# Rescheduling of the last item's feed-forward tail across the Pool, Scalar, Vector and Tensor engines

A Trainium2 kernel in raw Bass, reviewed for correctness before it was run.

## The reference

~~~python
import numpy as np
import jax
import jax.numpy as jnp
def _softmax(x, axis=-1):
    return jax.nn.softmax(x, axis=axis)
def _gelu(x):
    return jax.nn.gelu(x, approximate=True)
def _silu(x):
    return jax.nn.silu(x)
def _sigmoid(x):
    return jax.nn.sigmoid(x)
def _layernorm(x, axis=-1, eps=1e-05):
    m = jnp.mean(x, axis=axis, keepdims=True)
    v = jnp.var(x, axis=axis, keepdims=True)
    return (x - m) / jnp.sqrt(v + eps)
def _scatter_add(tgt, idx, src, axis=0):
    return tgt.at[idx].add(src)
def _segment_sum(src, seg, n):
    return jax.ops.segment_sum(src, seg, n)
kernel_name = 'mk_adaln_ffn_d1_seqx_r4_10e621'
def setup_inputs(seed: int=0):
    np.random.seed(seed)
    _w = jnp.asarray
    def _rec_inputs():
        import jax
        import jax.numpy as jnp
        _rk = jax.random.key(seed)
        x = -7.109e-05 + 0.9999 * jax.random.normal(jax.random.fold_in(_rk, 1), (8, 256, 1024), jnp.float32)
        _lenS = 256 - jax.random.randint(jax.random.fold_in(_rk, 7), (8,), 0, max(1, 256 // 4) + 1, jnp.int32)
        _lenS2 = 256 - jax.random.randint(jax.random.fold_in(_rk, 8), (8,), 0, max(1, 256 // 4) + 1, jnp.int32)
        itok_B_1_14 = jax.random.randint(jax.random.fold_in(_rk, 11), (8,), 1, 15, jnp.int32)
        return (x, itok_B_1_14)
    x, itok_B_1_14 = _rec_inputs()
    def _L0_cond_setup():
        import jax, jax.numpy as jnp
        import numpy as np
        B, S, D_IN = (8, 512, 1024)
        A, D_OUT = (16, 1024)
        key = jax.random.key(seed)
        k1, k2, k3 = jax.random.split(key, 3)
        x = jax.random.normal(k1, (B, S, D_IN), dtype=jnp.float32)
        weight = jax.random.normal(k2, (A, D_OUT, D_IN), dtype=jnp.float32) * 0.02
        adapter_ids = jax.random.randint(k3, (B,), 0, A, dtype=jnp.int64)
        return {'x': x, 'weight': weight, 'adapter_ids': adapter_ids}
    _L0_cond_all = _L0_cond_setup()
    _L0_cond_in = {k: v for k, v in _L0_cond_all.items() if k in ('weight',)}
    del _L0_cond_all
    def _L0_ffn_setup():
        import jax, jax.numpy as jnp
        import numpy as np
        EPS = 1e-05
        QMAX = 127.0
        def _fake_quant_lastdim(x):
            s = jnp.max(jnp.abs(x), axis=-1, keepdims=True) / QMAX
            s = jnp.maximum(s, 1e-08)
            q = jnp.clip(jnp.round(x / s), -QMAX, QMAX) * s
            return q
        def _dyn_quant_linear(x, w, b):
            xq = _fake_quant_lastdim(x)
            wq = _fake_quant_lastdim(w)
            return jnp.einsum('bti,oi->bto', xq, wq) + b
        def _layernorm(x, gamma, beta):
            mu = jnp.mean(x, axis=-1, keepdims=True)
            var = jnp.mean(jnp.square(x - mu), axis=-1, keepdims=True)
            return (x - mu) * jax.lax.rsqrt(var + EPS) * gamma + beta
        key = jax.random.key(seed)
        k1, k2, k3, k4, k5 = jax.random.split(key, 5)
        B, T, INTER, LLM = (8, 64, 1024, 1024)
        return {'vit_embeds': jax.random.normal(k1, (B, T, INTER), jnp.float32), 'gamma': jnp.ones((INTER,), jnp.float32), 'beta': jnp.zeros((INTER,), jnp.float32), 'w1': jax.random.normal(k2, (LLM, INTER), jnp.float32) * 0.02, 'b1': jax.random.normal(k3, (LLM,), jnp.float32) * 0.02, 'w3': jax.random.normal(k4, (LLM, LLM), jnp.float32) * 0.02, 'b3': jax.random.normal(k5, (LLM,), jnp.float32) * 0.02}
    _L0_ffn_all = _L0_ffn_setup()
    _L0_ffn_in = {k: v for k, v in _L0_ffn_all.items() if k in ('gamma', 'beta', 'w1', 'b1', 'w3', 'b3')}
    del _L0_ffn_all
    return {'x': x, 'itok_B_1_14': itok_B_1_14, 'L0_cond_weight': _L0_cond_in['weight'], 'L0_ffn_gamma': _L0_ffn_in['gamma'], 'L0_ffn_beta': _L0_ffn_in['beta'], 'L0_ffn_w1': _L0_ffn_in['w1'], 'L0_ffn_b1': _L0_ffn_in['b1'], 'L0_ffn_w3': _L0_ffn_in['w3'], 'L0_ffn_b3': _L0_ffn_in['b3']}
def reference(x, itok_B_1_14, L0_cond_weight, L0_ffn_gamma, L0_ffn_beta, L0_ffn_w1, L0_ffn_b1, L0_ffn_w3, L0_ffn_b3):
    import jax
    import jax.numpy as jnp
    def _L0_cond_ref(x, weight, adapter_ids):
        import jax, jax.numpy as jnp
        import numpy as np
        B, S, D_IN = (8, 512, 1024)
        A, D_OUT = (16, 1024)
        w = weight[adapter_ids]
        return jnp.einsum('bij,bkj->bik', x, w)
    def _L0_ffn_ref(vit_embeds, gamma, beta, w1, b1, w3, b3):
        import jax, jax.numpy as jnp
        import numpy as np
        EPS = 1e-05
        QMAX = 127.0
        def _fake_quant_lastdim(x):
            s = jnp.max(jnp.abs(x), axis=-1, keepdims=True) / QMAX
            s = jnp.maximum(s, 1e-08)
            q = jnp.clip(jnp.round(x / s), -QMAX, QMAX) * s
            return q
        def _dyn_quant_linear(x, w, b):
            xq = _fake_quant_lastdim(x)
            wq = _fake_quant_lastdim(w)
            return jnp.einsum('bti,oi->bto', xq, wq) + b
        def _layernorm(x, gamma, beta):
            mu = jnp.mean(x, axis=-1, keepdims=True)
            var = jnp.mean(jnp.square(x - mu), axis=-1, keepdims=True)
            return (x - mu) * jax.lax.rsqrt(var + EPS) * gamma + beta
        h = _layernorm(vit_embeds, gamma, beta)
        h = _dyn_quant_linear(h, w1, b1)
        h = jax.nn.gelu(h, approximate=False)
        h = _dyn_quant_linear(h, w3, b3)
        return h
    x = x + _L0_ffn_ref(_L0_cond_ref(x, L0_cond_weight, itok_B_1_14), L0_ffn_gamma, L0_ffn_beta, L0_ffn_w1, L0_ffn_b1, L0_ffn_w3, L0_ffn_b3)
    return x
_drawn_inputs = setup_inputs
def setup_inputs(seed=0):
    import zlib
    import numpy as np
    out = dict(_drawn_inputs(seed))
    spreads = {'L0_ffn_gamma': (1.0, 0.2), 'L0_ffn_beta': (0.0, 0.31)}
    factors = {'L0_ffn_b1': 6.731, 'L0_ffn_b3': 2.972}
    for name, (base, spread) in spreads.items():
        noise = np.random.default_rng([zlib.crc32(name.encode()), seed]).standard_normal(out[name].shape)
        drawn = base * np.exp(spread * noise) if base else spread * noise
        out[name] = jnp.asarray(drawn.astype(out[name].dtype))
    for name, factor in factors.items():
        out[name] = (out[name] * factor).astype(out[name].dtype)
    return out
~~~

## The kernel before

This version passed the check below.

Parts that the change does not touch are left out, as marked.

~~~python
from contextlib import ExitStack
import concourse.bass as bass
from concourse import mybir
F32 = mybir.dt.float32
F32R = mybir.dt.float32r
BF16 = mybir.dt.bfloat16
I16 = mybir.dt.int16
I32 = mybir.dt.int32
ALU = mybir.AluOpType
ACT = mybir.ActivationFunctionType
AX_X = mybir.AxisListType.X
P = 128
BLK = 32
BANK = 512
EPS = 1e-5
QMAX = 127.0
SMIN = 1e-8
MAGIC = 12582912.0
def adaln_ffn_kernel(nc, x, ids, weight, gamma, beta, w1, b1, w3, b3, out):
    B, S, D = x.shape
    N_ADAPTERS = weight.shape[0]
    TT = S // P
    KH = D // BANK
    CH = 2
    UNITS = KH * CH
    CB = D // P
    CU = CB // CH
    NQ = P // BLK
    JX = D // NQ
    JQ = JX // CH
    KB = BANK // BLK
    RT = D // P
    PREP = 2 * RT
    PARTS = (range(0, 4), range(4, 8), range(8, 10), range(10, 12), range(12, 14), range(14, 16))
    VECTOR_TILE = 12
    WORK_BANKS = 4
    HALVES = 2
    RB = BANK // P
    assert (TT, KH, UNITS) == (2, 2, 4) and CB * S == CU * BANK
    with ExitStack() as ctx:
        def sb(name, shape, dtype):
            return ctx.enter_context(nc.sbuf_tensor(name, shape, dtype))
        def psum(name, shape):
            return ctx.enter_context(nc.psum_tensor(name, shape, F32))
        def sem(name):
            return ctx.enter_context(nc.semaphore(name))
# ... lines 47 to 127 left out
        h_rounded = sem("h_rounded")
        h_transposed = sem("h_transposed")
        h_t_ready = sem("h_t_ready")
        ffn1_done = sem("ffn1_done")
        ffn1_scaled = sem("ffn1_scaled")
        ffn1_biased = sem("ffn1_biased")
# ... lines 134 to 137 left out
        g_rounded = sem("g_rounded")
        g_transposed = sem("g_transposed")
        g_t_ready = sem("g_t_ready")
        ffn2_done = sem("ffn2_done")
        ffn2_scaled = sem("ffn2_scaled")
        out_scaled = sem("out_scaled")
        out_ready = sem("out_ready")
        wq_max_ready = sem("wq_max_ready")
        wq_scale_ready = sem("wq_scale_ready")
        wq_inv_ready = sem("wq_inv_ready")
        wq_rounded = [sem(f"wq_rounded{part}") for part in range(len(PARTS))]
        wq_transposed = sem("wq_transposed")
        wq_ready = sem("wq_ready")
        wq_ready_last = sem("wq_ready_last")
        rows_ready = sem("rows_ready")
        last_gamma_done = sem("last_gamma_done")
        last_biased = sem("last_biased")
        last_gelu_done = sem("last_gelu_done")
        g_half_max_ready = sem("g_half_max_ready")
        last_rounded = sem("last_rounded")
        last_scaled = sem("last_scaled")
        last_out_ready = sem("last_out_ready")
        diag_ready = sem("diag_ready")
        scale_row_done = sem("scale_row_done")
        scale_row_ready = sem("scale_row_ready")
        def is_first(b):
            return isinstance(b, int) and b == 0
        def wait_past(eng, semaphore, count):
            if not (isinstance(count, int) and count <= 0):
                eng.wait_ge(semaphore, count)
        def unit_count(b, u):
            return UNITS * (b - 1) + u + 1
        x_first = o
        w_first = [w_nat[:, n].rearrange("p kb j -> p (kb j)").rearrange("p (rb j) -> p rb j", j=BANK)
                   for n in range(2)]
        def first_step(k):
            item, half = divmod(k, HALVES)
            blocks = slice(2 * half, 2 * half + 2)
            banks = (work_ps[:, blocks], y_ps[:, half], work_ps[:, blocks],
                     (y_ps[:, 1], work_ps[:, 2:4])[half], (y_ps[:, 0], work_ps[:, 0:2])[half])[item]
            if item > 0:
                return banks, w_hi[:, item - 1, blocks], w_lo[:, item - 1, blocks]
            columns = slice(CU * half, CU * (half + 1))
            return banks.rearrange("p b k -> p (b k)").rearrange("p (c s) -> p c s", s=S), x_hi[:, columns], x_lo[:, columns]
        x_nat = w_nat[:, 0].rearrange("p kb j -> p (kb j)").rearrange("p (sb j) -> p sb j", j=JX)
        x_nat_1 = a[:].rearrange("p t (k j) -> p (t k) j", j=JX)
        x_t = w_t[:, 0].rearrange("p c k -> p (c k)").rearrange("p (c s) -> p c s", s=S)
        x_t_1 = x_res[:].rearrange("p t (c s) -> p (t c) s", s=S)
        def is_second(b):
            return isinstance(b, int) and b == 1
        def wait_unit_used(eng, b, u):
            if u % CH == CH - 1:
# ... lines 190 to 305 left out
        def _(pool):
            def normalisers(b):
                mean, variance = (mean_var[:, :, k:k + 1].rearrange("p t o -> p (t o)") for k in (0, 1))
                pool.wait_ge(mean_var_ready, TT * (b + 1))
                pool.tensor_tensor(var_eps[:], variance, eps[:], ALU.add).then_inc(var_eps_ready, 1)
                pool.tensor_tensor(minus_mean[:], mean, minus_one[:], ALU.mult).then_inc(minus_mean_ready, 1)
                pool.wait_ge(var_eps_ready, b + 1)
                wait_past(pool, normed, TT * b)
                pool.tensor_tensor(rstd[:], var_eps[:], minus_half[:], ALU.pow).then_inc(rstd_ready, 1)
                pool.wait_ge(minus_mean_ready, b + 1)
                pool.wait_ge(rstd_ready, b + 1)
                pool.tensor_tensor(shift[:], minus_mean[:], rstd[:], ALU.mult).then_inc(shift_ready, 1)
            def scale_and_shift(f):
                for t in range(TT):
                    n = TT * f + t + 1
                    pool.wait_ge(normed, n)
                    pool.tensor_tensor(y[:, t, :], y[:, t, :], gamma_row, ALU.mult).then_inc(gamma_done, 1)
                    pool.wait_ge(gamma_done, n)
                    pool.tensor_tensor(y[:, t, :], y[:, t, :], beta_row, ALU.add).then_inc(h_ready, 1)
            def finish(f):
                for t in range(TT):
# ... lines 327 to 331 left out
                    pool.wait_ge(x_b3_ready, n)
                    pool.tensor_tensor(o[:, t, :], o[:, t, :], x_res[:, t, :], ALU.add).then_inc(out_ready, 1)
            def residual(f):
                pool.wait_ge(x_res_loaded, 16 * (f + 1))
                for t in range(TT):
                    pool.tensor_tensor(x_res[:, t, :], x_res[:, t, :], b3_row, ALU.add).then_inc(x_b3_ready, 1)
            def add_b1(f):
                for t in range(TT):
                    pool.wait_ge(ffn1_scaled, KH * (TT * f + t + 1))
                    pool.tensor_tensor(a[:, t, :], a[:, t, :], b1_row, ALU.add).then_inc(ffn1_biased, 1)
            def round_prep(part):
                pool.wait_ge(wq_inv_ready, part + 1)
                for i in PARTS[part]:
                    pool.tensor_scalar(prep_slot[i], prep_slot[i], wq_inv[:, i:i + 1], magic[:],
                                       ALU.mult, ALU.add).then_inc(wq_rounded[part], 1)
            def diagonal(n):
                pool.wait_ge(wq_scale_ready, (2, len(PARTS))[n])
                if n == 1:
                    pool.wait_ge(wq_transposed, PREP - 1)
                pool.tensor_tensor(diag[n].rearrange("p (i k) -> p i k", k=P),
                                   ident[:].unsqueeze(1).broadcast_to([P, RT, P]),
                                   wq_scale[:, RT * n:RT * (n + 1)].unsqueeze(2).broadcast_to([P, RT, P]),
                                   ALU.mult).then_inc(diag_ready, 1)
            def iteration(b):
                scale_and_shift(b - 1)
                if is_second(b):
                    diagonal(1)
                if not isinstance(b, int) or 2 <= b:
                    finish(b - 2)
                add_b1(b - 1)
# ... lines 362 to 368 left out
            pool.memset(minus_one[:], -1.0).then_inc(consts_ready, 1)
            pool.memset(eps[:], EPS).then_inc(consts_ready, 1)
            pool.wait_ge(consts_zeroed, 2)
            for eye in (ident, ident_16):
                pool.affine_select(out=eye[:], in_=eye[:], compare_op=ALU.not_equal, fill=1.0, base=0,
                                   pattern=[[-1, P]], channel_multiplier=1).then_inc(consts_ready, 1)
            pool.wait_ge(consts_ready, 7)
            pool.wait_ge(rows_loaded, 64)
            for k in range(4):
                pool.partition_broadcast(rows[:, k], rows_1[k]).then_inc(rows_ready, 1)
            diagonal(0)
            round_prep(2)
            round_prep(3)
            normalisers(0)
            iteration(1)
            with pool.Fori(2, B - 1) as b:
                iteration(b)
            iteration(B - 1)
            finish(B - 2)
            residual(B - 1)
        @block.scalar
        def _(act):
            def split_w(b, u):
                act.wait_ge(w_transposed, unit_count(b, u))
                wait_unit_used(act, b - 1, u)
                act.activation(w_hi[:, u], w_t[:, u % 2], ACT.Copy).then_inc(w_hi_ready, 1)
            def split_first(k):
                banks, hi, lo = first_step(k)
                act.wait_ge(first_transposed, k + 1)
                act.activation(hi, banks, ACT.Copy).then_inc(first_hi_ready, 1)
            def split_x(b, ch):
                half = slice(CU * ch, CU * (ch + 1))
                act.wait_ge(x_transposed, b)
                if ch == 0:
                    act.wait_ge(w_used, KH * b)
                else:
                    act.wait_ge(y_done, UNITS * b)
                act.activation(x_hi[:, half], (x_t_1 if is_second(b) else x_t)[:, half], ACT.Copy
                               ).then_inc(x_hi_ready, 1)
            def copy_y(b, kh):
                for t in range(TT):
                    act.wait_ge(y_done, UNITS * b + TT * kh + t + 1)
                    if kh == 0:
                        wait_past(act, h_transposed, TT * (b - 1) + t + 1)
                    act.activation(y[:, t, kh * BANK:(kh + 1) * BANK], y_ps[:, kh, t, :], ACT.Copy
                                   ).then_inc(y_copied, 1)
            def normalise(b, tiles=range(TT)):
                for t in tiles:
                    act.wait_ge(shift_ready, b + 1)
                    act.wait_ge(y_copied, UNITS * b + TT * (KH - 1) + t + 1)
                    act.activation(y[:, t, :], y[:, t, :], ACT.Identity, scale=rstd[:, t:t + 1],
                                   bias=shift[:, t:t + 1]).then_inc(normed, 1)
            def round_h(f, t):
                act.wait_ge(h_inv_ready, TT * f + t + 1)
                act.activation(y[:, t, :], y[:, t, :], ACT.Identity, scale=h_inv[:, t:t + 1], bias=magic[:]
                               ).then_inc(h_rounded, 1)
            def round_g(f, t):
                act.wait_ge(g_inv_ready, TT * f + t + 1)
                act.activation(a[:, t, :], a[:, t, :], ACT.Identity, scale=g_inv[:, t:t + 1], bias=magic[:]
                               ).then_inc(g_rounded, 1)
            def take_h(f, t):
                act.wait_ge(h_transposed, TT * f + t + 1)
                wait_past(act, ffn2_done, KH * (TT * (f - 1) + t + 1))
                act.activation(q_t[:, t], transposed(t, I16), ACT.Copy
                               ).then_inc(h_t_ready, 1)
            def take_g(f, t):
                act.wait_ge(g_transposed, TT * f + t + 1)
                act.wait_ge(ffn1_done, KH * (TT * f + t + 1))
                act.activation(q_t[:, t], transposed(t, I16), ACT.Copy
                               ).then_inc(g_t_ready, 1)
            def gelu(f, t):
                act.wait_ge(ffn1_biased, TT * f + t + 1)
                act.activation(a[:, t, :], a[:, t, :], ACT.Gelu).then_inc(g_ready, 1)
            def scale_ffn2(f, t):
                act.wait_ge(ffn2_done, KH * (TT * f + t + 1))
                wait_past(act, stored[t], 16 * f)
                act.activation(o[:, t, :].rearrange("p (h k) -> p h k", k=BANK), y_ps[:, t], ACT.Identity,
# ... lines 446 to 451 left out
            def take_prep(tiles):
                for i in tiles:
                    act.wait_ge(wq_transposed, i + 1)
                    act.activation(w_q[i // RT][:, :, (i % RT) * P:(i % RT + 1) * P], transposed(i % WORK_BANKS, I16), ACT.Copy).then_inc(wq_ready, 1)
            def take_scale_row(n):
                act.wait_ge(scale_row_done, n + 1)
                act.activation(w_scale_row[:, n, :].rearrange("p (h k) -> p h k", k=BANK), y_ps[:, 1 - n], ACT.Copy
                               ).then_inc(scale_row_ready, 1)
            def second_iteration():
# ... lines 461 to 472 left out
                split_w(2, 0)
                take_g(0, 0)
                round_g(0, 1)
                copy_y(1, 1)
                take_g(0, 1)
                split_x(2, 0)
                split_x(2, 1)
                scale_ffn2(0, 0)
                normalise(1)
                split_w(2, 1)
                scale_ffn2(0, 1)
            def iteration(b):
                last = isinstance(b, int) and b == B - 1
                f = b - 1
                round_h(f, 0)
                split_w(b, 2)
                take_h(f, 0)
                round_h(f, 1)
                take_h(f, 1)
                copy_y(b, 0)
                split_w(b, 3)
                gelu(f, 0)
                gelu(f, 1)
                round_g(f, 0)
                if not last:
                    split_w(b + 1, 0)
                round_g(f, 1)
                take_g(f, 0)
                copy_y(b, 1)
                take_g(f, 1)
                if not last:
                    split_w(b + 1, 1)
                if not last:
                    normalise(b, (0,))
                    split_x(b + 1, 0)
                scale_ffn2(f, 0)
                if not last:
                    normalise(b, (1,))
                    split_x(b + 1, 1)
                scale_ffn2(f, 1)
            def last_ffn():
                def gelu_half(t, half):
                    part = a[:, t, half * BANK:(half + 1) * BANK]
                    act.wait_ge(last_biased, KH * t + half + 1)
                    act.activation(part, part, ACT.Gelu).then_inc(last_gelu_done, 1)
                f = B - 1
                for t in range(TT):
                    take_h(f, t)
                for half in range(KH):
                    gelu_half(0, half)
                round_g(f, 0)
                gelu_half(1, 0)
                take_g(f, 0)
                gelu_half(1, 1)
                take_g(f, 1)
            act.wait_ge(consts_ready, 7)
            act.activation(act_warm[:], magic[:], ACT.Gelu).then_inc(act_warmed, 1)
            for k in range(HALVES * 3):
                split_first(k)
            for k in range(HALVES * 3, HALVES * 4):
                split_first(k)
            round_prep(0)
            act.wait_ge(rows_ready, 4)
            copy_y(0, 0)
            take_prep(PARTS[0])
            for k in range(HALVES * 4, HALVES * 5):
                split_first(k)
            round_prep(1)
            take_prep(PARTS[1][:2])
            split_w(1, 0)
            split_x(1, 0)
            copy_y(0, 1)
            split_x(1, 1)
            take_prep(PARTS[1][2:])
            split_w(1, 1)
            take_prep(PARTS[2])
            normalise(0)
            take_prep(PARTS[3])
            second_iteration()
# ... lines 552 to 556 left out
        def _(dve):
# ... lines 558 to 570 left out
            def low_first(k):
                banks, hi, lo = first_step(k)
                dve.wait_ge(first_hi_ready, k + 1)
                dve.tensor_tensor(lo, banks, hi.bitcast(F32), ALU.subtract).then_inc(first_lo_ready, 1)
            def transpose_x(b):
                dve.wait_ge(x_loaded, 16 * NQ * b)
                second = is_second(b)
                if not second:
                    dve.wait_ge(w_lo_ready, unit_count(b, 0))
                else:
                    dve.wait_ge(wq_transposed, 2 * TT)
                dst, src = (x_t_1, x_nat_1) if second else (x_t, x_nat)
                dve.transpose(dst.rearrange("p c (sb s) -> p sb c s", s=BLK),
                              src.rearrange("p sb (c r) -> p sb c r", r=BLK)).then_inc(x_transposed, 1)
            def low_x(b, ch):
                half = slice(CU * ch, CU * (ch + 1))
                dve.wait_ge(x_hi_ready, HALVES * (b - 1) + ch + 1)
                dve.tensor_tensor(x_lo[:, half], (x_t_1 if is_second(b) else x_t)[:, half],
                                  x_hi[:, half].bitcast(F32), ALU.subtract).then_inc(x_lo_ready, 1)
            def statistics(b, kh):
                for t in range(TT):
                    dve.wait_ge(y_copied, UNITS * b + TT * kh + t + 1)
                    if kh == 0:
                        wait_past(dve, mean_var_ready, TT * (b - 1) + t + 1)
                    dve.bn_stats(stats[:, t, kh, :], y[:, t, kh * BANK:(kh + 1) * BANK]).then_inc(y_stats, 1)
            def mean_and_variance(b):
                dve.wait_ge(consts_ready, 7)
                dve.wait_ge(y_stats, UNITS * b + UNITS)
                wait_past(dve, shift_ready, b)
                for t in range(TT):
                    dve.bn_aggr(mean_var[:, t, :], stats[:, t].rearrange("p h s -> p (h s)")
                                ).then_inc(mean_var_ready, 1)
            def scales(maximum, scale, inverse, n, max_n, max_ready, scale_ready, inv_ready):
                dve.wait_ge(max_ready, max_n)
                dve.tensor_scalar(scale, maximum, 1.0 / QMAX, SMIN, ALU.mult, ALU.max).then_inc(scale_ready, 1)
                dve.wait_ge(scale_ready, n)
                dve.reciprocal(inverse, scale).then_inc(inv_ready, 1)
            def scales_h(f, t):
                dve.wait_ge(h_ready, TT * f + t + 1)
                dve.tensor_reduce(h_max[:, t:t + 1], y[:, t, :], AX_X, ALU.max, apply_absolute_value=True
                                  ).then_inc(h_max_ready, 1)
                n = TT * f + t + 1
                scales(h_max[:, t:t + 1], h_scale[:, t:t + 1], h_inv[:, t:t + 1], n, n,
                       h_max_ready, h_scale_ready, h_inv_ready)
            def scales_g(f, t):
                dve.wait_ge(g_ready, TT * f + t + 1)
                dve.tensor_reduce(g_max[:, t:t + 1], a[:, t, :], AX_X, ALU.max, apply_absolute_value=True
                                  ).then_inc(g_max_ready, 1)
                n = TT * f + t + 1
                scales(g_max[:, t:t + 1], g_scale[:, t:t + 1], g_inv[:, t:t + 1], n, n,
                       g_max_ready, g_scale_ready, g_inv_ready)
            def scales_prep(part):
                tiles = PARTS[part]
                for i in tiles:
                    dve.wait_ge(prep_loaded[i], 16)
                    dve.tensor_reduce(wq_max[:, i:i + 1], prep_slot[i], AX_X, ALU.max, apply_absolute_value=True
                                      ).then_inc(wq_max_ready, 1)
                columns = slice(tiles[0], tiles[-1] + 1)
                scales(wq_max[:, columns], wq_scale[:, columns], wq_inv[:, columns], part + 1, tiles[-1] + 1,
                       wq_max_ready, wq_scale_ready, wq_inv_ready)
            def round_prep(part):
                dve.wait_ge(wq_inv_ready, part + 1)
                for i in PARTS[part]:
                    dve.tensor_scalar(prep_slot[i], prep_slot[i], wq_inv[:, i:i + 1], magic[:],
                                      ALU.mult, ALU.add).then_inc(wq_rounded[part], 1)
            def take_prep(tiles):
                for i in tiles:
                    dve.wait_ge(wq_transposed, i + 1)
                    dve.tensor_copy(w_q[i // RT][:, :, (i % RT) * P:(i % RT + 1) * P],
                                    transposed(i % WORK_BANKS, I16)).then_inc(wq_ready_last, 1)
            def rescale1(f, t):
                ps = y_ps[:, 1] if t == 0 else work_pair
                if is_first(f):
                    dve.wait_ge(scale_row_ready, 1)
                for half in range(KH):
                    cols = slice(half * BANK, (half + 1) * BANK)
                    dve.wait_ge(ffn1_done, KH * (TT * f + t) + half + 1)
                    dve.scalar_tensor_tensor(a[:, t, cols], ps[:, half, :], h_scale[:, t:t + 1],
                                             w_scale_row[:, 0, cols], ALU.mult, ALU.mult
# ... lines 650 to 670 left out
            def iteration(b):
# ... lines 672 to 681 left out
                rescale1(f, 1)
                if not last:
                    transpose_w(b + 1, 0)
                scales_g(f, 0)
                scales_g(f, 1)
                if not last:
                    transpose_w(b + 1, 1)
                    low_w(b + 1, 0)
                statistics(b, 1)
                mean_and_variance(b)
                if not last:
                    transpose_x(b + 1)
                    low_x(b + 1, 0)
                    low_w(b + 1, 1)
                    low_x(b + 1, 1)
            def last_ffn():
                f = B - 1
                def cols(half):
                    return slice(half * BANK, (half + 1) * BANK)
                def rescale_and_bias(t):
                    for half in range(KH):
                        n = KH * t + half + 1
                        part = a[:, t, cols(half)]
                        ps = y_ps[:, 1] if t == 0 else work_pair
                        dve.wait_ge(ffn1_done, KH * TT * f + n)
                        dve.scalar_tensor_tensor(part, ps[:, half, :], h_scale[:, t:t + 1],
                                                 w_scale_row[:, 0, cols(half)], ALU.mult, ALU.mult
                                                 ).then_inc(ffn1_scaled, 1)
                        dve.wait_ge(ffn1_scaled, KH * TT * f + n)
                        dve.tensor_tensor(part, part, b1_row[:, cols(half)], ALU.add).then_inc(last_biased, 1)
                def scales_of_halves(t):
                    for half in range(KH):
                        dve.wait_ge(last_gelu_done, KH * t + half + 1)
                        dve.tensor_reduce(g_half_max[:, t, half:half + 1], a[:, t, cols(half)], AX_X, ALU.max,
                                          apply_absolute_value=True).then_inc(g_half_max_ready, 1)
                    dve.wait_ge(g_half_max_ready, KH * (t + 1))
                    dve.tensor_tensor(g_max[:, t:t + 1], g_half_max[:, t, 0:1], g_half_max[:, t, 1:2], ALU.max
                                      ).then_inc(g_max_ready, 1)
                    n = TT * f + t + 1
                    scales(g_max[:, t:t + 1], g_scale[:, t:t + 1], g_inv[:, t:t + 1], n, n,
                           g_max_ready, g_scale_ready, g_inv_ready)
                for t in range(TT):
                    dve.wait_ge(mean_var_ready, TT * f + t + 1)
                    dve.scalar_tensor_tensor(y[:, t, :], y[:, t, :], mean_var[:, t, 0:1], gamma_row,
                                             ALU.subtract, ALU.mult).then_inc(last_gamma_done, 1)
                    dve.wait_ge(last_gamma_done, t + 1)
                    dve.wait_ge(rstd_ready, B)
                    dve.scalar_tensor_tensor(y[:, t, :], y[:, t, :], rstd[:, t:t + 1], beta_row,
                                             ALU.mult, ALU.add).then_inc(h_ready, 1)
                    scales_h(f, t)
                    dve.wait_ge(h_inv_ready, TT * f + t + 1)
                    dve.tensor_scalar(y[:, t, :], y[:, t, :], h_inv[:, t:t + 1], magic[:], ALU.mult, ALU.add
                                      ).then_inc(h_rounded, 1)
                rescale_and_bias(0)
                scales_of_halves(0)
                rescale_and_bias(1)
                scales_of_halves(1)
                dve.wait_ge(g_inv_ready, TT * B)
                dve.tensor_scalar(a[:, 1, :], a[:, 1, :], g_inv[:, 1:2], magic[:], ALU.mult, ALU.add
                                  ).then_inc(last_rounded, 1)
                for t in range(TT):
                    dve.wait_ge(stored[t], 16 * f)
                    dve.wait_ge(x_b3_ready, TT * f + t + 1)
                    for half in range(KH):
                        part = o[:, t, cols(half)]
                        dve.wait_ge(ffn2_done, KH * (TT * f + t) + half + 1)
                        dve.scalar_tensor_tensor(part, y_ps[:, t, half, :], g_scale[:, t:t + 1],
                                                 w_scale_row[:, 1, cols(half)], ALU.mult, ALU.mult
                                                 ).then_inc(last_scaled, 1)
                        dve.wait_ge(last_scaled, KH * t + half + 1)
                        dve.tensor_tensor(part, part, x_res[:, t, cols(half)], ALU.add
                                          ).then_inc(last_out_ready, 1)
            for k in range(HALVES * 3):
# ... lines 755 to 787 left out
        def _(pe):
            def adapter_unit(b, u, t):
                kh, ch = divmod(u, CH)
                for c in range(CU):
                    tokens = slice(t * P, (t + 1) * P)
                    hi, lo = x_hi[:, CU * ch + c, tokens], x_lo[:, CU * ch + c, tokens]
                    begin, end = ch == 0 and c == 0, ch == CH - 1 and c == CU - 1
                    ps = y_ps[:, kh, t, :]
                    pe.matmul(ps, hi, w_hi[:, u, c], start=begin, stop=False)
                    pe.matmul(ps, hi, w_lo[:, u, c], start=False, stop=False)
                    last = pe.matmul(ps, lo, w_hi[:, u, c], start=False, stop=end)
                if ch == CH - 1:
                    last.then_inc(y_done, 1)
                elif t == TT - 1:
                    last.then_inc(w_used, 1)
            def transpose_tile(src, n, done):
                halves = src.bitcast(BF16).rearrange("p (k two) -> p k two", two=2)[:, :, 0]
                blocks = transposed(n, BF16)
                for c in range(CB):
                    last = pe.transpose(blocks[:, c, :], halves[:, c * P:(c + 1) * P], ident_16[:])
                last.then_inc(done, 1)
            def ffn_half(t, w, ps, half, done):
                for c in range(CB):
                    last = pe.matmul(ps[:, half, :], q_t[:, t, c, :], w[:, c, half * BANK:(half + 1) * BANK],
                                     start=c == 0, stop=c == CB - 1)
                last.then_inc(done, 1)
            def transpose_h(f, t):
                pe.wait_ge(h_rounded, TT * f + t + 1)
                transpose_tile(y[:, t, :], t, h_transposed)
            def transpose_g(f, t):
                pe.wait_ge(g_rounded, TT * f + t + 1)
                transpose_tile(a[:, t, :], t, g_transposed)
            def transpose_first(k):
                item, half = divmod(k, HALVES)
                pe.wait_ge(first_loaded[k], 16)
                banks = first_step(k)[0]
                if item == 2:
                    pe.wait_ge(first_lo_ready, half + 1)
                elif item == 3:
                    pe.wait_ge(first_lo_ready, HALVES * 3 if half else HALVES * 2)
                elif item == 4 and half:
                    pe.wait_ge(wq_ready, 2)
                elif item == 4:
                    pe.wait_ge(y_copied, TT)
                for n in range(2):
                    c = 2 * half + n
                    for r in range(RB):
                        if item == 0:
                            dst, t = banks[:, 2 * n + r // TT, (r % TT) * P:(r % TT + 1) * P], r % TT
                            block = 2 * c + r // TT
                            src = x_first[:, t, block * P:(block + 1) * P]
                        else:
                            dst = banks[:, n, r * P:(r + 1) * P]
                            src = w_first[(item - 1) % 2][:, r, c * P:(c + 1) * P]
                        last = pe.transpose(dst, src, ident[:])
                last.then_inc(first_transposed, 1)
            def prepare(part, tiles=None):
                for i in tiles or PARTS[part]:
# ... lines 846 to 851 left out
            def scale_row(n):
                pe.wait_ge(diag_ready, n + 1)
                for half in range(KH):
                    last = pe.matmul(y_ps[:, 1 - n, half, :], ones[:], diag[n][:, half * BANK:(half + 1) * BANK],
                                     start=True, stop=True)
                last.then_inc(scale_row_done, 1)
            def adapter_waits(b, u):
                pe.wait_ge(w_lo_ready, unit_count(b, u))
# ... lines 860 to 868 left out
            def iteration(b):
# ... lines 870 to 890 left out
                wait_past(pe, ffn2_scaled, TT * f)
                pe.wait_ge(h_t_ready, TT * f + 1)
                ffn_half(0, w_q[0], y_ps[:, 1], 0, ffn1_done)
                if is_second(b):
                    prepare(5)
                    pe.wait_ge(wq_ready_last, 2)
                transpose_h(f, 1)
                ffn_half(0, w_q[0], y_ps[:, 1], 1, ffn1_done)
                pe.wait_ge(h_t_ready, TT * f + 2)
                if is_second(b):
                    pe.wait_ge(wq_ready_last, PREP - VECTOR_TILE)
                for half in range(KH):
                    ffn_half(1, w_q[0], work_pair, half, ffn1_done)
                adapter_waits(b, 2)
                adapter_unit(b, 2, 0)
# ... lines 906 to 908 left out
                    scale_row(1)
                adapter_waits(b, 3)
                adapter_unit(b, 3, 0)
                transpose_g(f, 0)
                adapter_unit(b, 3, 1)
                transpose_g(f, 1)
                pe.wait_ge(y_copied, UNITS * b + TT)
                if is_second(b):
                    pe.wait_ge(wq_ready, VECTOR_TILE)
                    pe.wait_ge(scale_row_ready, 2)
                pe.wait_ge(g_t_ready, TT * f + 1)
                for half in range(KH):
                    ffn_half(0, w_q[1], y_ps[:, 0], half, ffn2_done)
                pe.wait_ge(g_t_ready, TT * f + 2)
                pe.wait_ge(y_copied, UNITS * (b + 1))
                for half in range(KH):
                    ffn_half(1, w_q[1], y_ps[:, 1], half, ffn2_done)
            def last_ffn():
                f = B - 1
                transpose_h(f, 0)
                pe.wait_ge(ffn2_scaled, TT * f)
                pe.wait_ge(h_t_ready, TT * f + 1)
                for half in range(KH):
                    ffn_half(0, w_q[0], y_ps[:, 1], half, ffn1_done)
                transpose_h(f, 1)
                pe.wait_ge(h_t_ready, TT * f + 2)
                for half in range(KH):
                    ffn_half(1, w_q[0], work_pair, half, ffn1_done)
                transpose_g(f, 0)
                pe.wait_ge(g_t_ready, TT * f + 1)
                for half in range(KH):
                    ffn_half(0, w_q[1], y_ps[:, 0], half, ffn2_done)
                pe.wait_ge(last_rounded, 1)
                transpose_tile(a[:, 1, :], 1, g_transposed)
                pe.wait_ge(g_t_ready, TT * f + 2)
                for half in range(KH):
                    ffn_half(1, w_q[1], y_ps[:, 1], half, ffn2_done)
            def first_unit(u):
                pe.wait_ge(first_lo_ready, HALVES * (2 + u))
                for t in range(TT):
                    adapter_unit(0, u, t)
            pe.wait_ge(consts_ready, 7)
            for k in range(HALVES * 3):
                transpose_first(k)
            first_unit(0)
            for k in range(HALVES * 3, HALVES * 4):
                transpose_first(k)
            first_unit(1)
            prepare(0)
            pe.wait_ge(first_lo_ready, HALVES * 4)
            adapter_unit(0, 2, 0)
            for k in range(HALVES * 4, HALVES * 5):
                transpose_first(k)
            adapter_unit(0, 2, 1)
            prepare(1, PARTS[1][:2])
# ... lines 964 to 973 left out
_INPUTS = ("x", "itok_B_1_14", "L0_cond_weight", "L0_ffn_gamma", "L0_ffn_beta",
           "L0_ffn_w1", "L0_ffn_b1", "L0_ffn_w3", "L0_ffn_b3")
def kernel(**inputs):
# ... lines 977 to 981 left out
    for name in _INPUTS:
        array = np.ascontiguousarray(inputs[name])
        arrays[f"in_{name}"] = array
        args.append(nc.dram_tensor(f"in_{name}", array.shape, mybir.dt.from_np(array.dtype),
                                   kind="ExternalInput").ap())
    out = nc.dram_tensor("out", arrays["in_x"].shape, F32, kind="ExternalOutput").ap()
# ... lines 988 to 990 left out
~~~

## The change

The tail after the last adapter product is a serial chain, and this version shortens it. Token tile 1 of the last item is normalised on the Scalar engine and given gamma and beta on Pool, while the Vector engine handles tile 0. The transposed activations are handed to the Tensor engine in two halves counted by `last_taken`, so matmuls start after four blocks, and the transposes for tile 1 are placed inside tile 0's second product. The first product of tile 0 moves to `work_pair`, which is free early, so the previous item's `scale_ffn2(f - 1, 1)` can be deferred until tile 0 has been taken.

~~~diff
--- before.py
+++ after.py
@@ -153,8 +153,10 @@
         last_gamma_done = sem("last_gamma_done")
         last_biased = sem("last_biased")
         last_gelu_done = sem("last_gelu_done")
         g_half_max_ready = sem("g_half_max_ready")
+        last_h_ready = sem("last_h_ready")
+        last_taken = sem("last_taken")
         last_rounded = sem("last_rounded")
         last_scaled = sem("last_scaled")
         last_out_ready = sem("last_out_ready")
         diag_ready = sem("diag_ready")
@@ -383,8 +385,12 @@
             iteration(1)
             with pool.Fori(2, B - 1) as b:
                 iteration(b)
             iteration(B - 1)
+            pool.wait_ge(normed, TT * (B - 1) + 1)
+            pool.tensor_tensor(y[:, 1, :], y[:, 1, :], gamma_row, ALU.mult).then_inc(gamma_done, 1)
+            pool.wait_ge(gamma_done, TT * (B - 1) + 1)
+            pool.tensor_tensor(y[:, 1, :], y[:, 1, :], beta_row, ALU.add).then_inc(last_h_ready, 1)
             finish(B - 2)
             residual(B - 1)
         @block.scalar
         def _(act):
@@ -501,31 +507,41 @@
                 copy_y(b, 1)
                 take_g(f, 1)
                 if not last:
                     split_w(b + 1, 1)
-                if not last:
+                if last:
+                    normalise(b, (1,))
+                else:
                     normalise(b, (0,))
                     split_x(b + 1, 0)
                 scale_ffn2(f, 0)
                 if not last:
                     normalise(b, (1,))
                     split_x(b + 1, 1)
-                scale_ffn2(f, 1)
+                    scale_ffn2(f, 1)
             def last_ffn():
                 def gelu_half(t, half):
                     part = a[:, t, half * BANK:(half + 1) * BANK]
                     act.wait_ge(last_biased, KH * t + half + 1)
                     act.activation(part, part, ACT.Gelu).then_inc(last_gelu_done, 1)
+                def take_halves(t, transposes, count):
+                    act.wait_ge(transposes, count)
+                    for half in range(2):
+                        blocks = slice(CU * half, CU * (half + 1))
+                        act.activation(q_t[:, t, blocks], transposed(t, I16)[:, blocks], ACT.Copy
+                                       ).then_inc(last_taken, 1)
                 f = B - 1
-                for t in range(TT):
-                    take_h(f, t)
+                act.wait_ge(ffn2_done, KH * (TT * (f - 1) + 1))
+                take_halves(0, h_transposed, TT * f + 1)
+                scale_ffn2(f - 1, 1)
+                take_halves(1, h_transposed, TT * f + 2)
                 for half in range(KH):
                     gelu_half(0, half)
                 round_g(f, 0)
-                gelu_half(1, 0)
-                take_g(f, 0)
-                gelu_half(1, 1)
-                take_g(f, 1)
+                take_halves(0, g_transposed, TT * f + 1)
+                for half in range(KH):
+                    gelu_half(1, half)
+                take_halves(1, g_transposed, TT * f + 2)
             act.wait_ge(consts_ready, 7)
             act.activation(act_warm[:], magic[:], ACT.Gelu).then_inc(act_warmed, 1)
             for k in range(HALVES * 3):
                 split_first(k)
@@ -605,9 +621,12 @@
                 dve.tensor_scalar(scale, maximum, 1.0 / QMAX, SMIN, ALU.mult, ALU.max).then_inc(scale_ready, 1)
                 dve.wait_ge(scale_ready, n)
                 dve.reciprocal(inverse, scale).then_inc(inv_ready, 1)
             def scales_h(f, t):
-                dve.wait_ge(h_ready, TT * f + t + 1)
+                if isinstance(f, int) and f == B - 1 and t == 1:
+                    dve.wait_ge(last_h_ready, 1)
+                else:
+                    dve.wait_ge(h_ready, TT * f + t + 1)
                 dve.tensor_reduce(h_max[:, t:t + 1], y[:, t, :], AX_X, ALU.max, apply_absolute_value=True
                                   ).then_inc(h_max_ready, 1)
                 n = TT * f + t + 1
                 scales(h_max[:, t:t + 1], h_scale[:, t:t + 1], h_inv[:, t:t + 1], n, n,
@@ -701,9 +720,9 @@
                 def rescale_and_bias(t):
                     for half in range(KH):
                         n = KH * t + half + 1
                         part = a[:, t, cols(half)]
-                        ps = y_ps[:, 1] if t == 0 else work_pair
+                        ps = work_pair if t == 0 else y_ps[:, 1]
                         dve.wait_ge(ffn1_done, KH * TT * f + n)
                         dve.scalar_tensor_tensor(part, ps[:, half, :], h_scale[:, t:t + 1],
                                                  w_scale_row[:, 0, cols(half)], ALU.mult, ALU.mult
                                                  ).then_inc(ffn1_scaled, 1)
@@ -719,16 +738,16 @@
                                       ).then_inc(g_max_ready, 1)
                     n = TT * f + t + 1
                     scales(g_max[:, t:t + 1], g_scale[:, t:t + 1], g_inv[:, t:t + 1], n, n,
                            g_max_ready, g_scale_ready, g_inv_ready)
-                for t in range(TT):
-                    dve.wait_ge(mean_var_ready, TT * f + t + 1)
-                    dve.scalar_tensor_tensor(y[:, t, :], y[:, t, :], mean_var[:, t, 0:1], gamma_row,
-                                             ALU.subtract, ALU.mult).then_inc(last_gamma_done, 1)
-                    dve.wait_ge(last_gamma_done, t + 1)
-                    dve.wait_ge(rstd_ready, B)
-                    dve.scalar_tensor_tensor(y[:, t, :], y[:, t, :], rstd[:, t:t + 1], beta_row,
-                                             ALU.mult, ALU.add).then_inc(h_ready, 1)
+                dve.wait_ge(mean_var_ready, TT * f + 1)
+                dve.scalar_tensor_tensor(y[:, 0, :], y[:, 0, :], mean_var[:, 0, 0:1], gamma_row,
+                                         ALU.subtract, ALU.mult).then_inc(last_gamma_done, 1)
+                dve.wait_ge(last_gamma_done, 1)
+                dve.wait_ge(rstd_ready, B)
+                dve.scalar_tensor_tensor(y[:, 0, :], y[:, 0, :], rstd[:, 0:1], beta_row,
+                                         ALU.mult, ALU.add).then_inc(h_ready, 1)
+                for t in range(TT):
                     scales_h(f, t)
                     dve.wait_ge(h_inv_ready, TT * f + t + 1)
                     dve.tensor_scalar(y[:, t, :], y[:, t, :], h_inv[:, t:t + 1], magic[:], ALU.mult, ALU.add
                                       ).then_inc(h_rounded, 1)
@@ -805,13 +824,15 @@
                 blocks = transposed(n, BF16)
                 for c in range(CB):
                     last = pe.transpose(blocks[:, c, :], halves[:, c * P:(c + 1) * P], ident_16[:])
                 last.then_inc(done, 1)
-            def ffn_half(t, w, ps, half, done):
-                for c in range(CB):
+            def ffn_blocks(t, w, ps, half, blocks):
+                for c in blocks:
                     last = pe.matmul(ps[:, half, :], q_t[:, t, c, :], w[:, c, half * BANK:(half + 1) * BANK],
                                      start=c == 0, stop=c == CB - 1)
-                last.then_inc(done, 1)
+                return last
+            def ffn_half(t, w, ps, half, done):
+                ffn_blocks(t, w, ps, half, range(CB)).then_inc(done, 1)
             def transpose_h(f, t):
                 pe.wait_ge(h_rounded, TT * f + t + 1)
                 transpose_tile(y[:, t, :], t, h_transposed)
             def transpose_g(f, t):
@@ -923,27 +944,31 @@
                 pe.wait_ge(y_copied, UNITS * (b + 1))
                 for half in range(KH):
                     ffn_half(1, w_q[1], y_ps[:, 1], half, ffn2_done)
             def last_ffn():
+                def product(t, w, ps, taken, done):
+                    for half in range(2):
+                        pe.wait_ge(last_taken, taken + half + 1)
+                        last = ffn_blocks(t, w, ps, 0, range(CU * half, CU * (half + 1)))
+                    last.then_inc(done, 1)
                 f = B - 1
+                early, late = range(CB // 2 + 1), range(CB // 2 + 1, CB)
                 transpose_h(f, 0)
+                product(0, w_q[0], work_pair, 0, ffn1_done)
+                ffn_blocks(0, w_q[0], work_pair, 1, early)
+                transpose_h(f, 1)
+                ffn_blocks(0, w_q[0], work_pair, 1, late).then_inc(ffn1_done, 1)
                 pe.wait_ge(ffn2_scaled, TT * f)
-                pe.wait_ge(h_t_ready, TT * f + 1)
-                for half in range(KH):
-                    ffn_half(0, w_q[0], y_ps[:, 1], half, ffn1_done)
-                transpose_h(f, 1)
-                pe.wait_ge(h_t_ready, TT * f + 2)
-                for half in range(KH):
-                    ffn_half(1, w_q[0], work_pair, half, ffn1_done)
+                product(1, w_q[0], y_ps[:, 1], 2, ffn1_done)
+                ffn_half(1, w_q[0], y_ps[:, 1], 1, ffn1_done)
                 transpose_g(f, 0)
-                pe.wait_ge(g_t_ready, TT * f + 1)
-                for half in range(KH):
-                    ffn_half(0, w_q[1], y_ps[:, 0], half, ffn2_done)
+                product(0, w_q[1], y_ps[:, 0], 4, ffn2_done)
+                ffn_blocks(0, w_q[1], y_ps[:, 0], 1, early)
                 pe.wait_ge(last_rounded, 1)
                 transpose_tile(a[:, 1, :], 1, g_transposed)
-                pe.wait_ge(g_t_ready, TT * f + 2)
-                for half in range(KH):
-                    ffn_half(1, w_q[1], y_ps[:, 1], half, ffn2_done)
+                ffn_blocks(0, w_q[1], y_ps[:, 0], 1, late).then_inc(ffn2_done, 1)
+                product(1, w_q[1], y_ps[:, 1], 6, ffn2_done)
+                ffn_half(1, w_q[1], y_ps[:, 1], 1, ffn2_done)
             def first_unit(u):
                 pe.wait_ge(first_lo_ready, HALVES * (2 + u))
                 for t in range(TT):
                     adapter_unit(0, u, t)
~~~

## The check

The check is the build for the chip, then a run in the instruction-level simulator with its race detector on. The run must end, and the outputs must be finite and agree with the reference within bounds. The ways it can end:

A. it passes
B. a data race: two accesses to the same memory (SBUF, PSUM or DRAM) that nothing orders, a PSUM bank conflict among them
C. a semaphore race: a wait that different increments can meet, or an increment or clear that is not ordered with a wait and can change what the wait sees
D. deadlock or hang: instructions wait on each other for ever, whether the build finds the cycle, the simulator stops, or the run times out
E. NaN or inf turns up in an output or on the way
F. wrong values: finite, but they differ from the reference by more than the check allows
G. a read of memory that was never written or still holds another tile's data, or an access out of bounds
H. the build refuses the kernel: no space, an operand or instruction that the hardware rules do not allow, or a check of the builder such as low-precision accumulation
I. the chip stops the program with an error

## The review, before the run

Constants: B = 8, TT = KH = CH = 2, CB = 8, CU = 4. In the tail f = 7.

**PSUM banks, the riskiest part.** The two first-layer outputs swap places. The Tensor engine writes tile 0 to `work_pair` and tile 1 to `y_ps[:, 1]`; the Vector engine reads `ps = work_pair if t == 0 else y_ps[:, 1]`, so both sides agree.
- `work_pair` was last read by `rescale1(6, 1)`. The new write follows `h_rounded` 15, which the Vector engine raises later in its own program.
- `y_ps[:, 1]` was last read by `scale_ffn2(6, 1)`. `pe.wait_ge(ffn2_scaled, TT * f)` asks for 14, the count after that call, and also frees `y_ps[:, 0]`.
- The second layer's tile 1 overwrites `y_ps[:, 1]` after `pe.wait_ge(last_rounded, 1)`, raised after `rescale_and_bias(1)` has read it.
- `transpose_h(f, 1)` now runs inside an open group in `work_pair` half 1. `transposed` and `work_pair` are defined in omitted lines. The prep waits fit banks 0–1 for h and g and banks 2–3 for the pair. The old tail agrees: `transpose_g(f, 0)` was not ordered against the read of `work_pair`, so bank 0 cannot be in it. The Trainium skill's PSUM page makes the clearing of written bits a per-bank matter, so the open group survives. The adapter groups already span transposes.
- Bank 0 is reused for g after `last_taken` 2, bank 1 after 4. For h, `g_t_ready` 13 and 14 were awaited in iteration 7.

**`q_t`.** Tile 0 is overwritten after `ffn2_done` 26 = 2·(12+1). Tile 1 follows `scale_ffn2(6, 1)`, which waits for 28. `take_halves` drops `take_g`'s wait on `ffn1_done`. For tile 0, `round_g` depends on `rescale_and_bias(0)`, which waited for 30. For tile 1, `gelu_half(1, 1)` depends on 32. The halves are disjoint byte ranges.

**Counts.**
- `last_taken` rises 1–2, 3–4, 5–6, 7–8; `product` waits with bases 0, 2, 4, 6.
- `ffn1_done` and `ffn2_done` each gain four, 29 to 32, in the order t0h0, t0h1, t1h0, t1h1 that the Vector engine expects.
- `normed` goes from 14 to 15, `gamma_done` from 14 to 15. `h_ready` stops at 15 and nobody shown asks for 16. `last_h_ready` and `last_gamma_done` are 1 against waits of 1.
- `h_t_ready` and `g_t_ready` stop at 14. Their tail waits were removed.

**Tile 1 of `y`.** `normalise(7, (1,))` waits for `shift_ready` 8. `normalisers` raises it on every call, and `rstd_ready` 8 was already needed. That chain passes through `y_stats` 32, so the statistics reads are finished. Pool waits for `normed` 15, and `scales_h(7, 1)` waits for `last_h_ready`. The Vector engine touches only tile 0 before that.

**Deferred `scale_ffn2(6, 1)`.** It reads `g_scale[:, 1:2]`, rewritten by `scales_of_halves(1)`. That waits for gelu increments later in the Scalar program, so the read comes first. Pool's `finish(6)` runs later but nothing early needs it.

**Deadlock.** The Scalar engine holds `scale_ffn2(6, 1)` behind `h_transposed` 15. That needs `h_rounded` 15, which needs statistics and `rstd`, not `ffn2_scaled` 14. `h_rounded` 16 needs Pool and `normed` 15, raised before the tail. `g_transposed` 15 follows first-layer tile 1, whose `last_taken` 3–4 come before any tail gelu. `last_rounded` needs `gelu_half(1, ·)`, which follows `take_halves(0, g)` and does not need `g_transposed` 16. No cycle.

**Shapes and numerics.** `early` is blocks 0–4 and `late` is 5–7, so start and stop fall once each. Tile 1 uses the scale-and-shift form that every earlier item used. Two more semaphores should fit the 256 on the core that the skill's overview gives, of which some are reserved.

Least trusted: the swap of `work_pair` and `y_ps[:, 1]`, because it rests on an omitted bank layout.

A 91%, B 4%, C 1%, D 2%, E 0.3%, F 1%, G 0.3%, H 0.3%, I 0.1%.
Forecast: A.

## The result

The version passed the check.

## Which parts matter

Each of these was run through the same check:

- the change without its part at lines 387 to 505 (from `finish(B - 2)`) of the kernel before: deadlocked ("DeadlockException: Deadlock detected! / simulate(): machine quiescent with 50 timeline(s) still parked — deadlock: /   core 0 I-1088: parked on SemWait { wait: SyncWait { sync_type: semaphore, id: 163, ant_name: Some("h_transposed"), wait_mode: sem_ge_imm, wait_value: Some(16), wait_reg: None }, receive_overhead_ns: 8 }")
- the change without its part at lines 705 to 730 (from `ps = y_ps[:, 1] if t == 0 else work_pair`) of the kernel before: failed with a data race ("RaceCondition: Single-core race (core 0) / READ(y) without proper synchronization with prior op WRITE(y) which is Pool instruction #139, but this READ is only synchronized with Pool instructions through #137. / Prior Instruction I-753 :  PL TensorTensor wait:S[normed]>=15 out=[dt.float32@y_set+1024:[[2048, 128], [1, 1024]]] in=[dt.float32@y_set+1024:[[2048, 128], [1, 1024]], dt.float32@rows_set:[[4096, 128], [1, 1024]]] op=AluOpType.mult  update:S[gamma_done]++1")
- the change without its part at lines 809 to 945 (from `def ffn_half(t, w, ps, half, done):`) of the kernel before: deadlocked ("DeadlockException: Deadlock detected! / simulate(): machine quiescent with 63 timeline(s) still parked — deadlock: /   core 0 I-1095: parked on SemWait { wait: SyncWait { sync_type: semaphore, id: 163, ant_name: Some("h_transposed"), wait_mode: sem_ge_imm, wait_value: Some(16), wait_reg: None }, receive_overhead_ns: 8 }")

## Why

The change moves three handoffs in the last item's tail. With f = 7, each is closed by a count or by program order.

**Tile 1 of `y`.** Scalar, Pool and Vector now touch it in turn.
- `normalise(b, (1,))` waits for `shift_ready` 8. That wait stands behind the tile's statistics through `mean_var_ready`.
- Pool multiplies after `pool.wait_ge(normed, TT * (B - 1) + 1)`, which is 15. It adds beta after `gamma_done` 15 and raises `last_h_ready`.
- After its statistics, Vector next reads the tile in `scales_h(f, 1)`, behind `dve.wait_ge(last_h_ready, 1)`.

Two runs bear on this chain. One left out Pool's two operations and the Scalar `normalise`, and it deadlocked. In Scalar's code, `take_halves(1, h_transposed, TT * f + 2)` is the wait for 16 that was printed. TensorE's `transpose_h(f, 1)` waits for `h_rounded` 16. Vector would raise that after its wait on `last_h_ready`, which nothing then raises. Only one of the 50 parked timelines is printed; the rest is read from the code.

The other run restored the old Vector loop together with the old choice of `ps`. It raced: a read of `y` met Pool's multiply waiting on `normed` 15, at offset 1024, which is tile 1. The reading instruction is not printed. The loop's trip for t = 1, which takes `y[:, 1, :]` behind no wait on Pool's multiply, fits.

**The halves of `q_t`.** Scalar raises `last_taken` to 2, 4, 6 and 8. `product` waits from bases 0, 2, 4 and 6, one step before each four blocks. Half 1 needs no wait of its own, because all eight blocks are then in place.

The run with the old TensorE tail deadlocked on the same `h_transposed` wait. The old code holds `pe.wait_ge(h_t_ready, TT * f + 1)` between `transpose_h(f, 0)` and `transpose_h(f, 1)`. The new Scalar tail no longer raises `h_t_ready`, so TensorE stays there and `h_transposed` stays at 15.

Overwriting `q_t` is also ordered. The h data waits for `ffn2_done` 26 directly and 28 through `scale_ffn2(f - 1, 1)`. For g, the dropped `ffn1_done` waits are replaced by the path through Vector: `round_g(f, 0)` stands behind count 30 and `gelu_half(1, 1)` behind 32.

**The swapped PSUM outputs.** Tile 0 goes to `work_pair`. Its earlier reader, `rescale1(6, 1)`, precedes `h_rounded` 15 in Vector's program. Tile 1 goes to `y_ps[:, 1]` after `pe.wait_ge(ffn2_scaled, TT * f)`, which is 14.

The place of that wait matters. On Scalar, `take_halves(0, ...)` stands before `scale_ffn2(f - 1, 1)`. If TensorE held the wait before `transpose_h(f, 0)`, TensorE would wait for Scalar's scaling, and Scalar, one step earlier, for TensorE's transpose. That variant was not run, and the increment of `ffn2_scaled` is in lines left out.

**Interleaved transposes.** `early` is blocks 0–4 and `late` is 5–7, so start and stop each fall once. A transpose runs between them in another bank, as the passing run supports.

**Not settled.** No run isolates the bank swap: the run that reverted Vector's side of it stopped first on `y`, and the run that reverted TensorE's side deadlocked. The deferral of `scale_ffn2(f - 1, 1)` and the `early`/`late` split were not run alone either. The definitions of `transposed` and `work_pair` are left out.

## On a chip

The simulator pass does not show that the tail gets shorter. By the Trainium skill's SBUF page, a Vector instruction with two SBUF inputs and a GpSimd instruction that reads SBUF contend for the shared port pair, where the one that starts second waits, and the code can now run Pool's multiply on tile 1 beside Vector's `scalar_tensor_tensor` on tile 0. That would cost time and not values, and no chip run is shown.

## The review in hindsight

The forecast of a pass was right. Two of its steps bear most on the runs shown: noting that `h_t_ready` stops at 14 and that its tail waits were removed, and following tile 1 of `y` from `normalise` through Pool to `last_h_ready`. The runs with parts left out broke on these handoffs, and the review's deadlock paragraph had traced the same order for `h_rounded` 16 and `h_transposed`.

The place it trusted least, the swap of `work_pair` and `y_ps[:, 1]`, was not put to the test alone: the run that reverted Vector's side of it raced on `y` first, and the run that reverted TensorE's side deadlocked. The argument there is slightly uneven: "so bank 0 cannot be in it" settles bank 0 only. The transpose that newly falls inside an open `work_pair` group uses index 1. For index 1 the support is the prep waits: `wq_ready_last` 2 covers tiles 12 and 13, indices 0 and 1, before `transpose_h(f, 1)`, and 4 covers 14 and 15 before `work_pair`. The review names those waits but does not count them out.

## What to carry to other kernels

When a tile's work moves from one engine to another, check that the old owner no longer performs the moved steps and that the new owner's final increment is the one the next reader waits for: leaving one side behind gave a race in one run here and a deadlock in another. When a handoff gets a new semaphore, check every wait on the old one in the same tail for a count that is no longer reached, since the old TensorE tail parked the machine once `h_t_ready` was no longer raised there.
